# A change to a kernel

A Trainium2 kernel in Tile for eight cores. Each change is traced through the code before it is run; then its result is given, and at the end why.

## The inputs

From the reference program:

~~~python
kernel_name = 'mk_cond_resid_d1_seqx_r2_696c7f'
~~~

The reference program's inputs, by name, type and shape, before any split over the cores:

~~~text
x: bfloat16 [4, 1024, 512]
cond_256: bfloat16 [4, 128]
L0_cond_Wq: bfloat16 [512, 512]
L0_cond_Wk: bfloat16 [512, 512]
L0_cond_Wv: bfloat16 [512, 512]
L0_cond_Wo: bfloat16 [512, 512]
L0_cond_g1w: bfloat16 [512, 128]
L0_cond_g1b: bfloat16 [512]
L0_cond_b1w: bfloat16 [512, 128]
L0_cond_b1b: bfloat16 [512]
L0_cond_g2w: bfloat16 [512, 128]
L0_cond_g2b: bfloat16 [512]
L0_cond_b2w: bfloat16 [512, 128]
L0_cond_b2b: bfloat16 [512]
L0_cond_gate_w: bfloat16 [2048, 512]
L0_cond_hid_w: bfloat16 [2048, 512]
L0_cond_out_w: bfloat16 [512, 2048]
~~~

## The kernel

This version passes the check below.

~~~python
from contextlib import ExitStack
from itertools import chain
import concourse.bass as bass
from concourse import mybir
from concourse.libnrt import (
    PhysicalAddress,
    get_dma_mask_from_physical,
    logical_to_physical_core_id,
)
from concourse.masks import make_identity
from concourse.kernels.custom_comms.operand import DstId, remote_transfer
BF = mybir.dt.bfloat16
F32 = mybir.dt.float32
ALU = mybir.AluOpType
ACTF = mybir.ActivationFunctionType
ET = mybir.EngineType
P = 128
SC = 32.0 ** -0.5
EPS = 1e-6
SLOTS = (0, 1, 4, 5, 2, 3, 6, 7)
def input_shard_spec():
    eight = ("core_a", "core_b", "hbm")
    return {
        "x": (("core_a", "core_b"), None, None),
        "cond_256": (("core_a", "core_b"), None),
        "L0_cond_Wq": ("hbm", None),
        "L0_cond_Wk": ("hbm", None),
        "L0_cond_Wv": ("hbm", None),
        "L0_cond_gate_w": (eight, None),
        "L0_cond_hid_w": (eight, None),
        "L0_cond_out_w": (None, eight),
    }
def phys(arm, rank):
    base = arm.logical - arm.logical % 8
    return logical_to_physical_core_id(base + rank, arm.node_id_4, trn_type="TRN2")
def route(arm, rank):
    dst = phys(arm, rank)
    return PhysicalAddress.from_phys(dst, node_id=arm.node_id_4), get_dma_mask_from_physical(arm.pa.phys, dst)
def kernel(tc, ins, outs):
    nc = tc.nc
    W = {k[len("L0_cond_"):]: v for k, v in ins.items() if k.startswith("L0_cond_")}
    x, cond = ins["x"], ins["cond_256"]
    orow = outs[0][:, :, :].rearrange("b (h q) d -> (b h) q d", h=2)
    with ExitStack() as stack:
        stack.enter_context(tc.manual_schedule(engines={ET.PE, ET.Activation, ET.DVE, ET.Pool}))
        cp = stack.enter_context(tc.sbuf_pool(name="const", bufs=1))
        wp = stack.enter_context(tc.sbuf_pool(name="work", bufs=2))
        early_ctx = tc.sbuf_pool(name="early", bufs=1)
        ep = early_ctx.__enter__()
        pre_ctx = tc.psum_pool(name="pre", bufs=7)
        pp = pre_ctx.__enter__()
        every = cp.tile([P, 8, 3072], BF, name="every")
        PIECES = [(0, 2, 0, 512), (2, 1, 0, 512), (3, 1, 0, 256), (3, 1, 256, 512)]
        gats = {pc: cp.tile([P, 8, pc[1], pc[3] - pc[2]], BF, name=f"gat{i}") for i, pc in enumerate(PIECES)}
        ofull = [cp.tile([P, 2, 2, 256], BF, name=f"ofull{b}") for b in range(2)]
        mine = ep.tile([P, 3072], BF, name="mine")
        xs = ep.tile([P, 8, 512], BF, name="xs")
        gw = cp.tile([P, 4, 4, P], BF, name="gw")
        gb = cp.tile([P, 4, 4], BF, name="gb")
        tcol = cp.tile([P, 1], BF, name="tcol")
        wq = ep.tile([P, 2, 512], BF, name="wq")
        wk = ep.tile([P, 2, 512], BF, name="wk")
        wv = ep.tile([P, 2, 512], BF, name="wv")
        wg = ep.tile([P, 2, 512], BF, name="wg")
        wh = ep.tile([P, 2, 512], BF, name="wh")
        wd = ep.tile([P, 4, 256], BF, name="wd")
        wo = cp.tile([P, 4, 512], BF, name="wo")
        xo = cp.tile([P, 4, 512], BF, name="xo")
        ld = nc.sync.dma_start
        def xload(a):
            ld(out=xs[:, a:a + 2, :], in_=x[0, a * P:(a + 2) * P, :].rearrange("(t p) d -> p t d", p=P))
        def condload(i, n):
            ld(out=gw[:, i], in_=W[n + "w"].rearrange("(p c) t -> p c t", p=P))
            ld(out=gb[:, i], in_=W[n + "b"].rearrange("(p c) -> p c", p=P))
        def wload(t, n):
            ld(out=t[:], in_=W[n].rearrange("(a p) d -> p a d", p=P))
        xload(0)
        xload(4)
        ld(out=tcol[:], in_=cond[0, :].rearrange("(p o) -> p o", o=1))
        condload(0, "g1")
        condload(1, "b1")
        wload(wk, "Wk")
        wload(wq, "Wq")
        xload(2)
        xload(6)
        wload(wv, "Wv")
        wload(wg, "gate_w")
        wload(wh, "hid_w")
        wload(wd, "out_w")
        wload(wo, "Wo")
        condload(2, "g2")
        condload(3, "b2")
        pid = nc.sync.partition_id()
        own0 = nc.sync.snap((pid % 2) * 512)
        ld(out=xo[:], in_=x[0, bass.ds(own0, 512), :].rearrange("(t p) d -> p t d", p=P))
        ident = cp.tile([P, P], BF, name="ident")
        nhalf = cp.tile([P, 8], F32, name="nhalf")
        warm = cp.tile([P, 1], F32, name="warm")
        hot = cp.tile([P, 512], BF, name="hot")
        nc.vector.memset(hot[:], 0.0)
        vv = cp.tile([P, 8, 8, 33], BF, name="vv")
        nc.vector.memset(warm[:], 0.0)
        nc.scalar.activation(warm[:], warm[:], ACTF.Exp)
        nc.gpsimd.memset(nhalf[:], -0.5)
        make_identity(nc, ident[:])
        nc.gpsimd.memset(vv[:, :, :, 32:33], 1.0)
        ms = cp.tile([P, 8], F32, name="ms")
        rs = cp.tile([P, 8], F32, name="rs")
        xr = ep.tile([P, 8, 512], BF, name="xr")
        xnT = ep.tile([P, 4, 1024], BF, name="xnT")
        gbv = cp.tile([P, 4, 4], F32, name="gbv")
        gT = [cp.tile([P, 8, P], BF, name=f"gT{i}") for i in range(2)]
        wqT = ep.tile([P, 4, 256], BF, name="wqT")
        wkT = ep.tile([P, 4, 256], BF, name="wkT")
        wvT = ep.tile([P, 4, 256], BF, name="wvT")
        woT = cp.tile([P, 4, 512], BF, name="woT")
        qT = cp.tile([P, 2, 1024], BF, name="qT")
        kT = cp.tile([P, 2, 1024], BF, name="kT")
        def rms(ssq, rstd, n):
            v = wp.tile([P, 8], F32, name="rmsv")
            nc.vector.tensor_scalar(v[:, :n], ssq, 1.0 / 512, EPS, ALU.mult, ALU.add)
            nc.gpsimd.tensor_tensor(rstd, v[:, :n], nhalf[:, :n], ALU.pow)
        def sumsq(a):
            junk = wp.tile([P, 512], BF, name="junk")
            nc.scalar.activation(junk[:], xs[:, a], ACTF.Square, accum_out=ms[:, a:a + 1])
            junk = wp.tile([P, 512], BF, name="junkv")
            nc.vector.tensor_tensor_reduce(junk[:], xs[:, a + 1], xs[:, a + 1], 1.0, 0.0, ALU.mult, ALU.add, ms[:, a + 1:a + 2])
            rms(ms[:, a:a + 2], rs[:, a:a + 2], 2)
        def rescale(a):
            for t in (a, a + 1):
                nc.vector.tensor_scalar(xr[:, t], xs[:, t], rs[:, t:t + 1], None, ALU.mult)
        def copy(eng, dst, src):
            (nc.vector.tensor_copy if eng == "v" else nc.scalar.copy)(dst, src)
        def wtrans_group(pool, tag, dst, src, na, b0, per, eng, stride=False):
            pt = pool.tile([P, per, na * P], BF, name=tag)
            for b in range(per):
                for a in range(na):
                    s = src[:, a, b0 + b::4] if stride else src[:, a, (b0 + b) * P:(b0 + b + 1) * P]
                    nc.tensor.transpose(pt[:, b, a * P:(a + 1) * P], s, ident[:])
            copy(eng, dst[:, b0:b0 + per, :], pt[:])
        def cond_trans(pool, tag, i0, eng):
            pt = pool.tile([P, 8, P], BF, name=tag)
            for i in range(2):
                for c in range(4):
                    nc.tensor.transpose(pt[:, i * 4 + c], gw[:, i0 + i, c], ident[:])
            copy(eng, gT[i0 // 2][:], pt[:])
        def cond_mm(pool, tag, i0):
            pv = pool.tile([P, 8], F32, name=tag)
            for j in range(8):
                nc.tensor.matmul(pv[:, j:j + 1], gT[i0 // 2][:, j], tcol[:], start=j == 0, stop=True, skip_group_check=True)
            nc.vector.tensor_tensor(gbv[:, i0:i0 + 2].rearrange("p i c -> p (i c)"), pv[:],
                                    gb[:, i0:i0 + 2].rearrange("p i c -> p (i c)"), ALU.add)
        def affine(c, hb, src, eng):
            dst = xnT[:, c, hb * 512:(hb + 1) * 512]
            if eng == "a":
                nc.scalar.activation(dst, src, ACTF.Identity, bias=gbv[:, 1, c:c + 1], scale=gbv[:, 0, c:c + 1])
            else:
                nc.vector.tensor_scalar(dst, src, gbv[:, 0, c:c + 1], gbv[:, 1, c:c + 1], ALU.mult, ALU.add)
        def proj_mm(ps, w, quad, tb_, c):
            nc.tensor.matmul(ps[:], w[:, c, quad * P:(quad + 1) * P], xnT[:, c, tb_ * 512:(tb_ + 1) * 512], start=c == 0, stop=c == 3)
        def proj(dst, w, quad, tb_, key):
            ps = psm.tile([P, 512], F32, name="mm")
            for c in range(4):
                proj_mm(ps, w, quad, tb_, c)
            nc.vector.tensor_copy(dst[:, quad, tb_ * 512:(tb_ + 1) * 512], ps[:])
            done.add((key, quad, tb_))
            yield 1060
        def vproj(s):
            ps = psm.tile([P, 2, 256], F32, name="mm")
            for i in range(2):
                for c in range(4):
                    nc.tensor.matmul(ps[:, i], xnT[:, c, (s + i) * P:(s + i + 1) * P], wvT[:, c, :], start=c == 0, stop=c == 3)
            nc.vector.tensor_copy(vv[:, s:s + 2, :, 0:32], ps[:].rearrange("p s (h d) -> p s h d", h=8))
            done.update({("v", s), ("v", s + 1)})
            yield 1060
        def run(g):
            for _ in g:
                pass
        done = set()
        hpt = pp.tile([P, 512], F32, name="heat", bufs=1)
        def heat(n):
            for _ in range(n):
                nc.tensor.matmul(hpt[:], hot[:, 0:P], hot[:], start=True, stop=True)
        heat(10)
        sumsq(0)
        sumsq(4)
        rescale(0)
        rescale(4)
        pts = [pp.tile([P, 512], BF, name="pre") for c in range(4)]
        def xt(hs):
            for c in range(4):
                for s in (2 * hs, 2 * hs + 1):
                    nc.tensor.transpose(pts[c][:, s * P:(s + 1) * P], xr[:, SLOTS[s], c::4], ident[:])
        cond_trans(pp, "pre", 0, "a")
        xt(0)
        wtrans_group(pp, "pre", wkT, wk, 2, 0, 4, "a", True)
        xt(1)
        cond_mm(pp, "pre", 0)
        wtrans_group(pp, "pre", wqT, wq, 2, 0, 4, "a", True)
        for c in range(4):
            affine(c, 0, pts[c][:], "v")
        def sq_act(a):
            junk = wp.tile([P, 512], BF, name="junk")
            nc.scalar.activation(junk[:], xs[:, a], ACTF.Square, accum_out=ms[:, a:a + 1])
        def sq_dve(a):
            junk = wp.tile([P, 512], BF, name="junkv")
            nc.vector.tensor_tensor_reduce(junk[:], xs[:, a], xs[:, a], 1.0, 0.0, ALU.mult, ALU.add, ms[:, a:a + 1])
        sq_act(2)
        sq_act(6)
        sq_act(7)
        sq_dve(3)
        rms(ms[:, 2:4], rs[:, 2:4], 2)
        heat(2)
        psk = pp.tile([P, 512], F32, name="pre")
        for c in range(4):
            proj_mm(psk, wkT, 0, 0, c)
            if c < 3:
                heat(1)
        copy("v", kT[:, 0, 0:512], psk[:])
        psq = pp.tile([P, 512], F32, name="pre")
        for c in range(4):
            proj_mm(psq, wqT, 0, 0, c)
        copy("a", qT[:, 0, 0:512], psq[:])
        rms(ms[:, 6:8], rs[:, 6:8], 2)
        rescale(2)
        wtrans_group(pp, "pre", wvT, wv, 2, 0, 4, "v", True)
        rescale(6)
        heat(2)
        done.update({("k", 0, 0), ("q", 0, 0)})
        for gt in gats.values():
            nc.gpsimd.memzero(gt[:])
        pre_ctx.__exit__(None, None, None)
        pss = stack.enter_context(tc.psum_pool(name="ps_s", bufs=2, reuse_waits="tile"))
        psa = stack.enter_context(tc.psum_pool(name="ps_acc", bufs=2, reuse_waits="tile"))
        psm = stack.enter_context(tc.psum_pool(name="ps_mm", bufs=2, reuse_waits="tile"))
        cc = stack.enter_context(tc.collective(
            replica_groups=[list(range(8))],
            shared_outs=[every[:], ofull[0][:], ofull[1][:]] + [gt[:] for gt in gats.values()], sems=7))
        state = {}
        def filler_a():
            pt = [psm.tile([P, 2, 512], BF, name="mm") for _ in range(2)]
            for hc in range(2):
                for c in (2 * hc, 2 * hc + 1):
                    for s in range(4):
                        nc.tensor.transpose(pt[hc][:, c % 2, s * P:(s + 1) * P], xr[:, SLOTS[4 + s], c::4], ident[:])
                for c in (2 * hc, 2 * hc + 1):
                    affine(c, 1, pt[hc][:, c % 2], "v")
                yield 560
            yield from vproj(0)
            yield from proj(kT, wkT, 0, 1, "k")
            yield from vproj(2)
            mv = mine[:].rearrange("p (w k h) -> p w k h", w=3, k=4)
            for dst, src in ((mv[:, 0], wg), (mv[:, 1], wh)):
                wtrans_group(psm, "mm", dst, src, 2, 0, 4, "v", True)
                yield 560
            wtrans_group(psm, "mm", mine[:, 2048:3072].rearrange("p (k h) -> p k h", k=2), wd, 4, 0, 2, "v")
            yield 560
            done.add("mine")
            state["inc"] = cc.remote_dma_broadcast_einops(every[:], mine[:], remote_sem=cc.sems[0], repeat="R p f -> S p R f")
            yield from vproj(4)
            yield from proj(kT, wkT, 1, 0, "k")
            yield from proj(qT, wqT, 1, 0, "q")
            yield from vproj(6)
            yield from proj(kT, wkT, 1, 1, "k")
            for quad in range(2):
                yield from proj(qT, wqT, quad, 1, "q")
            done.add("early")
            for b0 in (0, 2):
                wtrans_group(psm, "mm", woT, wo, 4, b0, 2, "v")
                yield 560
            cond_trans(psm, "mm", 2, "v")
            yield 560
            cond_mm(psm, "mm", 2)
            yield 100
        ob = [cp.tile([P, 4, 256], BF, name=f"ob{b}") for b in range(2)]
        ms2 = cp.tile([P, 4], F32, name="ms2")
        rs2 = cp.tile([P, 4], F32, name="rs2")
        class Fill:
            def __init__(self):
                self.q = []
                self.debt = 0.0
            def one(self):
                try:
                    return next(self.q[0])
                except StopIteration:
                    self.q.pop(0)
                    return 0
            def step(self, ns):
                self.debt += ns
                while self.q and self.debt > 0:
                    self.debt -= abs(self.one())
                if not self.q:
                    self.debt = 0.0
            def until(self, key):
                while key not in done:
                    self.debt -= self.one()
            def drain(self):
                while self.q:
                    self.one()
        fill = Fill()
        units = [(b, (2 * q, 2 * q + 1), m) for b in range(2) for q in range(2) for m in range(8)]
        Sx, accs = {}, {}
        def emit_qk(u):
            b, ps, m = u
            quad = ps[0] // 2
            fill.until(("q", quad, b))
            fill.until(("k", quad, m // 4))
            S = [pss.tile([P, 2, 512], F32, name="S") for _ in ps]
            for n, p in enumerate(ps):
                for i in range(2):
                    h = 2 * p + i
                    r = slice(32 * (h % 4), 32 * (h % 4) + 32)
                    nc.tensor.matmul(S[n][:, i], kT[r, quad, m * P:(m + 1) * P], qT[r, quad, b * 512:(b + 1) * 512], start=True, stop=True)
            for n, p in enumerate(ps):
                pT = wp.tile([P, 2, 512], BF, name="pT", bufs=8)
                nc.scalar.activation(pT[:], S[n][:], ACTF.Exp, scale=SC)
                Sx[b, p, m] = pT
        def emit_pv(u):
            b, ps, m = u
            fill.until(("v", m))
            for p in ps:
                if m == 0:
                    accs[b, p] = psa.tile([P, 8, 33], F32, name="acc")
                acc = accs[b, p]
                pT = Sx.pop((b, p, m))
                for i in range(2):
                    for t in range(4):
                        k = i * 4 + t
                        nc.tensor.matmul(acc[:, k], pT[:, i, t * P:(t + 1) * P], vv[:, m, 2 * p + i], start=(m == 0 and k == 0), stop=m == 7, skip_group_check=True)
                if m == 7:
                    rec = wp.tile([P, 8], F32, name="rec")
                    nc.vector.reciprocal(rec[:], acc[:, :, 32])
                    dst = ob[b][:, :, p * 64:(p + 1) * 64].rearrange("p t (i d) -> p i t d", i=2)
                    nc.vector.tensor_tensor(
                        dst, acc[:, :, 0:32].rearrange("p (i t) d -> p i t d", i=2),
                        rec[:].rearrange("p (i t) -> p i t", i=2).unsqueeze(3).to_broadcast([P, 2, 4, 32]), ALU.mult)
        def exchange(b):
            for arm in tc.SwitchCoreId([ET.Pool], n=256):
                s = arm.logical % 2
                tr = []
                for d in range(2):
                    pa, mask = route(arm, arm.logical % 8 - s + d)
                    tr.append(remote_transfer(
                        dst_ids=[DstId(rid=pa.rid, pnc=pa.pnc)], dma_engine_mask=mask & (0xFF00 if d else 0xFF),
                        remote_sem=cc.sems[1 + b].sem, src=ob[b][:, 2 * d:2 * d + 2, :], dst=ofull[b][:, s]))
                cc.remote_dma_fused(tr)
        late = {}
        def mlp(b, ghpool, ghname, wide):
            lp = late["lp"]
            x1, xx = late["x1"], late["xx"]
            yield -3500
            cc.wait_inc(cc.sems[1 + b], 16, acquire=[ofull[b][:]])
            oT = lp.tile([P, 4, 256], BF, name="oT")
            pt = psm.tile([P, 4, 256], BF, name="mm")
            for c in range(4):
                for t in range(2):
                    nc.tensor.transpose(pt[:, c, t * P:(t + 1) * P], ofull[b][:, c // 2, t, (c % 2) * P:(c % 2 + 1) * P], ident[:])
            nc.vector.tensor_copy(oT[:], pt[:])
            yield 560
            yield -900
            xr2 = lp.tile([P, 2, 512], BF, name="xr2")
            for t in range(2):
                ps = psm.tile([P, 512], F32, name="mm")
                for c in range(4):
                    nc.tensor.matmul(ps[:], oT[:, c, t * P:(t + 1) * P], woT[:, c, :], start=c == 0, stop=c == 3)
                g = 2 * b + t
                nc.vector.tensor_tensor(x1[:, g], ps[:], xo[:, g], ALU.add)
                junk = lp.tile([P, 512], BF, name="junk2")
                if wide:
                    nc.scalar.activation(junk[:], x1[:, g], ACTF.Square, accum_out=ms2[:, g:g + 1])
                else:
                    nc.vector.tensor_tensor_reduce(junk[:], x1[:, g], x1[:, g], 1.0, 0.0, ALU.mult, ALU.add, ms2[:, g:g + 1])
                yield 1060
            rms(ms2[:, 2 * b:2 * b + 2], rs2[:, 2 * b:2 * b + 2], 2)
            for t in range(2):
                g = 2 * b + t
                nc.gpsimd.tensor_tensor(xx[:, g], x1[:, g], xo[:, g], ALU.add)
            yield -3500
            for t in range(2):
                g = 2 * b + t
                nc.vector.tensor_scalar(xr2[:, t], x1[:, g], rs2[:, g:g + 1], None, ALU.mult)
            x2T = lp.tile([P, 4, 256], BF, name="x2T")
            pt = psm.tile([P, 4, 256], BF, name="mm")
            for c in range(4):
                for t in range(2):
                    nc.tensor.transpose(pt[:, c, t * P:(t + 1) * P], xr2[:, t, c::4], ident[:])
            for c in range(4):
                nc.vector.tensor_scalar(x2T[:, c], pt[:, c], gbv[:, 2, c:c + 1], gbv[:, 3, c:c + 1], ALU.mult, ALU.add)
            yield 560
            yield -900
            h = lp.tile([P, 16, 256], BF, name="h")
            if b == 0:
                cc.wait_inc(cc.sems[0], state["inc"], acquire=[every[:]])
            h0 = 0
            while h0 < 16:
                n = 2 if "attn" in done and h0 % 2 == 0 else 1
                gh = (pss if "attn" in done else psm).tile([P, 2, n, 256], F32, name="S" if "attn" in done else "mm")
                for wi in range(2):
                    for q in range(n):
                        r, o = (h0 + q) // 2, ((h0 + q) % 2) * P
                        for k in range(4):
                            f = wi * 1024 + k * 256 + o
                            nc.tensor.matmul(gh[:, wi, q], every[:, r, f:f + P], x2T[:, k], start=k == 0, stop=k == 3)
                th = lp.tile([P, n, 256], BF, name="th", bufs=3)
                nc.scalar.activation(th[:], gh[:, 0], ACTF.Tanh, scale=0.5)
                t1 = lp.tile([P, n, 256], F32, name="t1", bufs=3)
                nc.vector.scalar_tensor_tensor(t1[:], th[:], 1.0, gh[:, 0], ALU.add, ALU.mult)
                nc.vector.scalar_tensor_tensor(h[:, h0:h0 + n], t1[:], 0.5, gh[:, 1], ALU.mult, ALU.mult)
                h0 += n
                yield 1070 * n
            done.add(("h", b))
            res = lp.tile([P, 2, 512], BF, name="res")
            pieces = [(0, 0, 512), (1, 0, 256), (1, 256, 512)] if wide else [(0, 0, 512), (1, 0, 512)]
            for t, c0, c1 in pieces:
                ps = psm.tile([P, 512], F32, name="mm")
                for hc in range(16):
                    r, o = hc // 2, 2048 + (hc % 2) * 512
                    nc.tensor.matmul(ps[:, c0:c1], h[:, hc, t * P:(t + 1) * P], every[:, r, o + c0:o + c1], start=hc == 0, stop=hc == 15)
                    yield 0.52 * (c1 - c0)
                nc.vector.tensor_tensor(res[:, t, c0:c1], ps[:, c0:c1], xx[:, 2 * b + t, c0:c1], ALU.add)
                if wide:
                    sem = cc.sems[4 + t + (c0 > 0)]
                    send(2 * b + t, 1, c0, c1, res[:, t:t + 1, c0:c1], sem)
                    recv(2 * b + t, 1, c0, c1, sem)
            if not wide:
                send(0, 2, 0, 512, res[:], cc.sems[3])
        stores = []
        def store(dst, src):
            st = nc.sync.dma_start(out=dst, in_=src)
            for other in stores:
                tc.declare_no_dep(st.ins, other.ins, reason="output stores are disjoint")
            stores.append(st)
        def send(g, n, c0, c1, src, sem):
            for arm in tc.SwitchCoreId([ET.Pool], n=256):
                rank = arm.logical % 8
                if rank:
                    pa, mask = route(arm, 0)
                    cc.remote_dma(gats[g, n, c0, c1][:, rank], src, remote_sem=sem, pid=pa.pnc, routing_id=pa.rid, dma_engine_mask=mask)
            store(orow[0, g * P:(g + n) * P, c0:c1].rearrange("(t p) d -> p t d", p=P), src)
        def recv(g, n, c0, c1, sem):
            for arm in tc.SwitchCoreId([ET.Pool], n=256):
                if arm.logical % 8 == 0:
                    tot = sum(bin(get_dma_mask_from_physical(phys(arm, r), arm.pa.phys)).count("1") for r in range(1, 8))
                    cc.wait_inc(sem, tot, acquire=[gats[g, n, c0, c1][:]])
            for t in range(n):
                store(orow[1:8, (g + t) * P:(g + t + 1) * P, c0:c1].rearrange("r p d -> p r d"), gats[g, n, c0, c1][:, 1:8, t])
        def late_recv():
            recv(0, 2, 0, 512, cc.sems[3])
            yield 0
        LAG = 4
        fill.q.append(filler_a())
        nq = npv = 0
        issued = consumed = clock = 0
        for i in range(len(units) + LAG):
            if i < len(units):
                clock += len(units[i][1])
            else:
                clock += 1
            while nq < len(units) and issued + len(units[nq][1]) <= clock + 1:
                u = units[nq]
                if u == (1, (0, 1), 0):
                    fill.until("early")
                    early_ctx.__exit__(None, None, None)
                    late["lp"] = lp = stack.enter_context(tc.sbuf_pool(name="late", bufs=2, reuse_waits="tile"))
                    late["x1"] = lp.tile([P, 4, 512], F32, name="x1", bufs=1)
                    late["xx"] = lp.tile([P, 4, 512], F32, name="xx", bufs=1)
                emit_qk(u)
                nq += 1
                issued += len(u[1])
            while npv < len(units) and consumed + len(units[npv][1]) <= clock - LAG:
                u = units[npv]
                emit_pv(u)
                npv += 1
                consumed += len(u[1])
                if u == (0, (2, 3), 7):
                    exchange(0)
                    fill.q.append(chain(mlp(0, psm, "mm", False), late_recv()))
                if u == units[-1]:
                    exchange(1)
            if i < 31:
                fill.step(1100 if i == 0 else 1350 if i < 8 else 700 if i < 17 else 1000 if i < 21 else 1600)
        while npv < len(units):
            emit_pv(units[npv])
            npv += 1
            if npv == len(units):
                exchange(1)
        done.add("attn")
        last = mlp(1, pss, "S", True)
        pauses = 0
        for ns in last:
            if ns < 0:
                fill.step(-ns)
                pauses += 1
            if pauses == 4:
                fill.drain()
        fill.drain()
~~~

## The check

Each version is built for the chip and then run in the instruction-level simulator with its race detector on. The run must end, and the outputs must be finite and agree with the reference within bounds. A version can fail by a data race, a semaphore race, a deadlock, NaN or inf, wrong values, a read of memory that it has not written, or a refusal by the build. The simulator fills memory that was never written with NaN and refuses most reads of bytes that still belong to an earlier tile. Tile gives a tile its slot at its first write; tiles of one tag take their slots in the order in which the code first writes them, while other ready work may be reordered; a deadlock over slots is found when the kernel is built.

## Change 1, to the kernel above

~~~diff
--- before.py
+++ after.py
@@ -17,6 +17,8 @@
 P = 128
 SC = 32.0 ** -0.5
 EPS = 1e-6
+REC_LO, REC_HI = 1e-18, 1e18
+I32 = mybir.dt.int32
 SLOTS = (0, 1, 4, 5, 2, 3, 6, 7)
 def input_shard_spec():
     eight = ("core_a", "core_b", "hbm")
@@ -273,6 +275,11 @@
             cond_mm(psm, "mm", 2)
             yield 100
         ob = [cp.tile([P, 4, 256], BF, name=f"ob{b}") for b in range(2)]
+        recs = [cp.tile([P, 4, 8], F32, name=f"recs{b}") for b in range(2)]
+        cnt = cp.tile([P, 2], BF, name="cnt")
+        ones = cp.tile([P, 1], BF, name="ones")
+        nc.gpsimd.memset(ones[:], 1.0)
+        flag = cp.tile([1, 2], I32, name="flag")
         ms2 = cp.tile([P, 4], F32, name="ms2")
         rs2 = cp.tile([P, 4], F32, name="rs2")
         class Fill:
@@ -328,12 +335,46 @@
                         k = i * 4 + t
                         nc.tensor.matmul(acc[:, k], pT[:, i, t * P:(t + 1) * P], vv[:, m, 2 * p + i], start=(m == 0 and k == 0), stop=m == 7, skip_group_check=True)
                 if m == 7:
-                    rec = wp.tile([P, 8], F32, name="rec")
-                    nc.vector.reciprocal(rec[:], acc[:, :, 32])
+                    rec = recs[b][:, p]
+                    nc.vector.reciprocal(rec, acc[:, :, 32])
                     dst = ob[b][:, :, p * 64:(p + 1) * 64].rearrange("p t (i d) -> p i t d", i=2)
                     nc.vector.tensor_tensor(
                         dst, acc[:, :, 0:32].rearrange("p (i t) d -> p i t d", i=2),
-                        rec[:].rearrange("p (i t) -> p i t", i=2).unsqueeze(3).to_broadcast([P, 2, 4, 32]), ALU.mult)
+                        rec.rearrange("p (i t) -> p i t", i=2).unsqueeze(3).to_broadcast([P, 2, 4, 32]), ALU.mult)
+        def guard_count(b):
+            t = wp.tile([P, 32], F32, name="gt")
+            r = recs[b][:].rearrange("p a k -> p (a k)")
+            nc.vector.tensor_scalar(t[:], r, REC_LO, None, ALU.is_ge)
+            nc.vector.scalar_tensor_tensor(t[:], r, REC_HI, t[:], ALU.is_le, ALU.mult, accum_out=cnt[:, b:b + 1])
+        def guard_flag(b):
+            ps = psm.tile([1, 1], F32, name="mm")
+            nc.tensor.matmul(ps[:], cnt[:, b:b + 1], ones[:], start=True, stop=True)
+            nc.vector.tensor_copy(flag[:, b:b + 1], ps[:])
+        def guard(b):
+            v = nc.values_load(flag[:, b:b + 1], engines=[ET.PE, ET.Activation, ET.DVE], min_val=0, max_val=4096)
+            with tc.If(v < 4096, preferred_fallthrough_block=False):
+                for h in range(8):
+                    r = slice(32 * (h % 4), 32 * (h % 4) + 32)
+                    for t in range(4):
+                        q0 = b * 512 + t * P
+                        S = pss.tile([P, 2, 512], F32, name="S")
+                        for i in range(2):
+                            nc.tensor.matmul(S[:, i], qT[r, h // 4, q0:q0 + P], kT[r, h // 4, i * 512:(i + 1) * 512], start=True, stop=True)
+                        mx = wp.tile([P, 4], F32, name="mx")
+                        nc.vector.reduce_max(mx[:, 0:1], S[:].rearrange("p i q -> p (i q)"), axis=mybir.AxisListType.X)
+                        nc.vector.tensor_scalar(mx[:, 1:2], mx[:, 0:1], -SC, None, ALU.mult)
+                        pT = wp.tile([P, 2, 512], BF, name="pT", bufs=8)
+                        nc.scalar.activation(pT[:], S[:], ACTF.Exp, bias=mx[:, 1:2], scale=SC, accum_out=mx[:, 2:3])
+                        nc.vector.reciprocal(mx[:, 3:4], mx[:, 2:3])
+                        pt = psm.tile([P, 8, P], BF, name="mm")
+                        for m in range(8):
+                            nc.tensor.transpose(pt[:, m], pT[:, m // 4, (m % 4) * P:(m % 4 + 1) * P], ident[:])
+                        pn = wp.tile([P, 2, 512], BF, name="pT", bufs=8)
+                        nc.vector.tensor_copy(pn[:].rearrange("p i q -> p (i q)"), pt[:].rearrange("p m q -> p (m q)"))
+                        po = psm.tile([P, 32], F32, name="mm")
+                        for m in range(8):
+                            nc.tensor.matmul(po[:], pn[:, m // 4, (m % 4) * P:(m % 4 + 1) * P], vv[:, m, h, 0:32], start=m == 0, stop=m == 7)
+                        nc.vector.tensor_scalar(ob[b][:, t, h * 32:(h + 1) * 32], po[:], mx[:, 3:4], None, ALU.mult)
         def exchange(b):
             for arm in tc.SwitchCoreId([ET.Pool], n=256):
                 s = arm.logical % 2
@@ -375,10 +416,10 @@
             for t in range(2):
                 g = 2 * b + t
                 nc.gpsimd.tensor_tensor(xx[:, g], x1[:, g], xo[:, g], ALU.add)
-            yield -3500
             for t in range(2):
                 g = 2 * b + t
                 nc.vector.tensor_scalar(xr2[:, t], x1[:, g], rs2[:, g:g + 1], None, ALU.mult)
+            yield -3500
             x2T = lp.tile([P, 4, 256], BF, name="x2T")
             pt = psm.tile([P, 4, 256], BF, name="mm")
             for c in range(4):
@@ -473,18 +514,25 @@
                 npv += 1
                 consumed += len(u[1])
                 if u == (0, (2, 3), 7):
+                    guard_count(0)
+                elif u == (1, (0, 1), 0):
+                    guard_flag(0)
+                elif u == (1, (0, 1), 1):
+                    guard(0)
                     exchange(0)
                     fill.q.append(chain(mlp(0, psm, "mm", False), late_recv()))
-                if u == units[-1]:
-                    exchange(1)
             if i < 31:
                 fill.step(1100 if i == 0 else 1350 if i < 8 else 700 if i < 17 else 1000 if i < 21 else 1600)
         while npv < len(units):
             emit_pv(units[npv])
             npv += 1
-            if npv == len(units):
-                exchange(1)
         done.add("attn")
+        guard_count(1)
+        fill.step(2140)
+        guard_flag(1)
+        fill.step(1600)
+        guard(1)
+        exchange(1)
         last = mlp(1, pss, "S", True)
         pauses = 0
         for ns in last:
~~~

### Trace

1. The hunks in order.
- Constants: `REC_LO, REC_HI`, `I32`.
- New const tiles: `recs[b]` [P,4,8] F32, `cnt` [P,2] BF, `ones` [P,1] BF (Pool memset), `flag` [1,2] I32.
- `emit_pv`: the reciprocal goes to `recs[b][:, p]` instead of a rotating `rec`.
- New functions: `guard_count` (tag `gt`), `guard_flag` (tag `mm`), and `guard`, a runtime `tc.If` using tags `S`, `mx`, `pT`, `mm`.
- `mlp`: one `yield -3500` moves below the `xr2` scaling.
- Main loop: the guards are added, `exchange(0)` comes two units later, and `exchange(1)` comes after the loop with two extra `fill.step` calls.

2. `recs` view. `rec = recs[b][:, p]` has shape [P,8], the same as the old tile. `reciprocal(rec, acc[:, :, 32])` writes it and the multiply reads it on VectorE, with `rec.rearrange("p (i t) -> p i t", i=2)`. Each (b,p) has its own 8 columns, so no reuse hazard arises. All four p of b=0 are written at m=7 of (0,(0,1)) and (0,(2,3)). `guard_count(0)` is called just after the second, so every one of the 32 columns has a writer.

3. `guard_count` arithmetic. `t = r >= 1e-18` gives 1 or 0. Then `(r <= 1e18) * t` with `accum_out=cnt[:, b:b+1]` gives at most 32 per partition, exact in bf16. Is a bf16 accumulator output refused as low precision? The kernel's other `accum_out` targets are F32. The Trainium skill gives VectorE fp32 internal compute and names no such refusal for a bf16 accumulator output; the integer 32 loses nothing. Whether the builder checks this op's accumulator dtype is not on the printed lines. It remains the main build risk.

4. `guard_flag`. lhsT `cnt[:, b:b+1]` is [128,1] bf16 and rhs `ones` is [128,1] bf16, so the output is [1,1] F32. `ones` is written by the Pool memset before use, under Tile's tracked dependency. The sum is 128*32 = 4096, exact in fp32 PSUM. VectorE copies it from PSUM to int32 in SBUF, which converts. The maximum 4096 agrees with `max_val=4096`. All operands are legal for their engines.

5. Is the branch taken? Denominators are sums of 1024 exponentials, and the unguarded code gives correct outputs. The reciprocals lie far inside 1e-18..1e18, so v = 4096 and `v < 4096` is false. The three engines in the `engines` list are PE, Activation and DVE. The body uses exactly `nc.tensor`, `nc.scalar` and `nc.vector`; no DMA or Pool operation sits inside. Pool's `exchange` reads `ob[b]` afterwards, and Tile generates the semaphores across the If.

6. Body shapes, since it must build. `S[:, i]` is [128,512] F32, one bank per matmul, with K=32 rows `r` on both operands. `reduce_max` runs along the free dimension. `pt` [P,8,128] BF is 2048 bytes, one bank, bf16 as a transpose requires. `po` is [128,32]. The destination columns `h*32` equal the old `p*64 + i*32` with h=2p+i, and t is the same query tile. Keys come in the same slot order as `vv`. These agree.

7. PSUM slots. Banks: `S` 2×2, `acc` 2×1, `mm` 2×1, eight in all, unchanged. At `guard_flag(0)` the filler has passed "early", and every later yield of `filler_a` comes after its evacuating copy, so no `mm` tile is held. At `guard(1)` `mlp(0)` may be suspended inside `for hc in range(16)` holding one `mm`. The guard then needs `pt` until its copy and `po` until its scale, one at a time; the second slot serves both in turn.

8. `pT` slots. After i=0 the clock is 2; generally issued = clock and consumed = clock−4. At `guard(0)` four `pT` tiles await their PV, leaving four of eight slots. Each guard trip holds a `pT` and a `pn`; there are 32 trips, 64 tiles. Would the fifth guard tile need a slot whose reader comes after the If? Slots come from a pool of free ones, and the first trip's pair is released by its transposes and matmuls inside the body. Two live tiles against four free slots closes with no cycle, under that allocation. At `guard(1)` none are outstanding: the last clock is 64+4 = 68, consumed reaches 64.

9. That count also means the `while npv` tail never runs, so removing its `exchange(1)` loses nothing; the in-loop call is replaced by the one after `guard(1)`. `exchange(0)` at (1,(0,1),1) still precedes the append of `mlp(0)`. `late["lp"]` exists because QK of (1,(0,1),0) is emitted earlier.

10. Cross-core order. Could `recv(0)` on rank 0 now precede `exchange(1)` and stall others? It waits on `sems[3]`, fed by sends that need only each core's `exchange(0)` and `every`. Every core emits the same program order, and no send depends on a later exchange. `mlp(1)`'s wait on `sems[2]` comes after `exchange(1)` on both partners. No cycle. The semaphore counts and indices do not change.

11. Moved yield. `mlp` still yields negatives four times, so `pauses == 4` holds. The `xr2` scaling reads `rs2` and `x1`, both already written; the dependency on Pool's `rms` is tracked. `mlp(0)` and `mlp(1)` use different `g` columns. `done.add("attn")` before the extra steps sends `mlp(0)`'s `gh` to `pss`, where n=2 takes 4096 bytes, the slot size, and it is consumed before the yield.

12. Space in bytes, late phase. Const is about 124,700: `every` 49,152, `gats` 32,768, the rest about 42,800. Work is about 20,800, late 60,416. Together that is about 205,900 against about 212,800. The change adds about 256 (`recs`) + 256 (`gt`) + under 300 for small tiles, less `rec`: under 900. Around 6 KB remain.

13. Weighing. No race, cycle or unwritten read follows from the printed lines. The riskiest new access is the runtime If reusing `pT` with four tiles outstanding, closed by two live against four free slots; `cnt` as a bf16 accumulator is the remaining doubt at build. The forecast is that the version passes.

Verdict before the run: it passes the check (chance of passing: 69 in 100).

### Result

The version deadlocked.

~~~text
concourse.bass_interp.DeadlockException: Deadlock detected!
Tile pT_1047 (needed by I-1040, BassTileConditionalBlock from kernel.py::355) is waiting for a slot of tag 'pT' (without tag= or offset=, a tile's tag is its name) of pool 'work' (bufs=8); only 4 of that tag's slots are held (by pT_1008, pT_1010, pT_977, pT_979), but this control-flow block can't start until as many are free as its body uses.
If the tiles on a line above must be live at the same time, raise bufs= for their tag or give some of them another tag.
Core 0, ins I-2001, BassTileSwitchBlock from kernel.py::379 deadlocked waiting for instruction I-1070, InstTensorScalarPtr from kernel.py::377 to complete in instruction I-2001
Core 0, ins I-2001, BassTileSwitchBlock from kernel.py::379 deadlocked waiting for instruction I-1520, InstTensorScalarPtr from kernel.py::377 to complete in instruction I-2001
Core 0,
~~~

## Trying a fix

The message says that I-1040, the `tc.If` of line 355, needs `pT_1047` while four slots are held, and that the block cannot start until as many are free as its body uses. At `guard(0)`, i = 18: QK is issued to 38 tiles and PV consumed to 34, so two units hold `pT_977`, `pT_979`, `pT_1008` and `pT_1010`. Their `emit_pv` calls follow the block. The body writes 64 `pT` tiles, likely counted as all eight slots; step 8's two live tiles are not the measure. The Switch I-2001 of line 379 waits behind line 377. The body's `pT` and `pn` lines set this off. The rest is cut off. They need slots that no outer tile holds; a tag of their own supplies these and leaves the PV lag alone. `S`, `mm` and `mx` have no holder across either guard.

~~~diff
--- before.py
+++ after.py
@@ -364,5 +364,5 @@
                         nc.vector.reduce_max(mx[:, 0:1], S[:].rearrange("p i q -> p (i q)"), axis=mybir.AxisListType.X)
                         nc.vector.tensor_scalar(mx[:, 1:2], mx[:, 0:1], -SC, None, ALU.mult)
-                        pT = wp.tile([P, 2, 512], BF, name="pT", bufs=8)
+                        pT = wp.tile([P, 2, 512], BF, name="gp", bufs=2)
                         nc.scalar.activation(pT[:], S[:], ACTF.Exp, bias=mx[:, 1:2], scale=SC, accum_out=mx[:, 2:3])
                         nc.vector.reciprocal(mx[:, 3:4], mx[:, 2:3])
@@ -370,5 +370,5 @@
                         for m in range(8):
                             nc.tensor.transpose(pt[:, m], pT[:, m // 4, (m % 4) * P:(m % 4 + 1) * P], ident[:])
-                        pn = wp.tile([P, 2, 512], BF, name="pT", bufs=8)
+                        pn = wp.tile([P, 2, 512], BF, name="gp", bufs=2)
                         nc.vector.tensor_copy(pn[:].rearrange("p i q -> p (i q)"), pt[:].rearrange("p m q -> p (m q)"))
                         po = psm.tile([P, 32], F32, name="mm")
~~~

Tag `gp` is used only in the body, so both its slots are free when either block starts, and a trip has at most two such tiles live. It costs 4,096 bytes: about 210,500 of about 212,800 in the late phase. At `guard(1)` the fill debt is 0 with `h0` at 10, so `mlp(0)` is suspended between `gh` tiles and holds neither `mm` nor `S`. The thin space margin and a fault hidden behind the deadlock remain. Chance of passing: 83 in 100.

The patched version passed the check.

The run confirms that the guard lacked free slots of tag `pT`, and that slots which no outer tile holds are enough; the patched version was not run on a chip. The patch cures the fault. It gives up 4,096 bytes, and the body's choice among eight slots for two. The try says "At `guard(0)`, i = 18", "38 tiles" and "34": these are i = 19, 40 and 36, still four apart. At `guard(1)` "the fill debt is 0" should be -1,000; `h0` is 10 as stated.

## Why change 1 failed

The rule comes from the message: a control-flow block starts only when as many slots of a tag are free as its whole body uses. With four of eight free it still could not start, so the body counts for more than four; the exact count is not printed. The last readers of the held tiles are `acc` matmuls emitted after the block on PE, an engine that the If occupies and that `tc.manual_schedule` keeps in written order, so block and readers wait for each other. Before the change `pT` was safe, since no conditional body used it.

On a chip. The build stops while the instructions are being ordered, so no program exists and nothing reaches a chip.

The trace in hindsight. Step 8 failed. It counted the four outstanding tiles correctly, then assumed that slots inside the If are handed out and released trip by trip against the outside pool. It did not test that against an If scheduled as one discrete unit. Step 13 repeats the error when it calls the reuse "closed by two live against four free slots".

Step 7 reasons the same way about `mm`: with one held, "the second slot serves both in turn". Under the message's rule a held `mm` could block the guard, whose body has `pt` and `po` on the two slots. The order of `fill.step` calls saves it: at `guard(1)`, `mlp(0)` is suspended at `h0` = 10, before the output loop that holds `ps` across yields.

Step 3's doubt over the bf16 `cnt` is answered for the builder: the patched version keeps it and passes. Step 10 speaks of `recv` stalling, but `wait_inc` itself, as called here, holds no engine. The counts in steps 9 and 12 stand.

To carry over. When a runtime `tc.If` is placed in a pipelined stream, check each tag its body uses for tiles that are still live and whose last reader is emitted after the block. Count the slots the whole body uses against those free at its start, not the tiles live in one trip.
